# A change to a kernel

A Trainium2 kernel in raw Bass. Each change is traced through the code before it is run; then its result is given, and at the end why.

## The inputs

From the reference program:

~~~python
kernel_name = 'mk_xattn_seq_d1_seqx_r2_56a0f2'
~~~

The reference program's inputs, by name, type and shape:

~~~text
x: float32 [16, 256, 512]
ctx_1024: float32 [16, 256, 512]
L0_xattn_Wk: float32 [512, 512]
L0_xattn_bk: float32 [512]
L0_xattn_Wv: float32 [512, 512]
L0_xattn_bv: float32 [512]
L0_xattn_Wo: float32 [512, 512]
L0_xattn_bo: float32 [512]
L0_xattn_gammas: float32 [16, 1, 1]
L0_xattn_ln1_w: float32 [512]
L0_xattn_ln1_b: float32 [512]
L0_xattn_W1: float32 [2048, 512]
L0_xattn_b1: float32 [2048]
L0_xattn_W2: float32 [512, 2048]
L0_xattn_b2: float32 [512]
L0_xattn_ln2_w: float32 [512]
L0_xattn_ln2_b: float32 [512]
~~~

## The kernel

This version passes the check below. Parts that the changes do not touch are left out, as marked.

~~~python
from contextlib import ExitStack
import concourse.bass as bass
from concourse import mybir
F32 = mybir.dt.float32
F32R = mybir.dt.float32r
I32 = mybir.dt.int32
ALU = mybir.AluOpType
ACT = mybir.ActivationFunctionType
AX_X = mybir.AxisListType.X
P = 128
NEG = -1e32
EPS_LN = 1e-5
R_MAX = 132.54745276195996
R_TINY = 1e-30
def build(nc, x_rows, x_t, ctx_t, wk, bk, wv, bv, wo, bo, gammas, ln1_w, ln1_b,
          w1, b1, w2, b2, ln2_w, ln2_b, out):
    B, S, D = x_rows.shape
    H = gammas.shape[0]
    F = b1.shape[1] * P
    DK = D // H
    KT = D // P
    RT = S // P
    NQ = D // P
    HQ = P // DK
    FT = F // P
    SCALE = 1.0 / float(DK) ** 0.5
    assert RT == 2 and HQ == 4 and NQ == 4
    LATE, EARLY = S, P
    SPAN = LATE + EARLY
    BLK = SPAN + 2
    QW = HQ * BLK
    GR = 512
    GT = GR // P
    NG = B * S // GR
    x1_dram = nc.dram_tensor("x1_rows", (B * S, D), F32, kind="Internal").ap()
# ... lines 36 to 39 left out
    with ExitStack() as whole:
        def sem(name):
            return whole.enter_context(nc.semaphore(name))
        def tensor(stack, name, shape, dt=F32):
            return stack.enter_context(nc.sbuf_tensor(name, shape, dt))
        bank = [whole.enter_context(nc.psum_tensor(f"bank{i}", [P, 512], F32)) for i in range(8)]
# ... lines 46 to 61 left out
        zi_wide = tensor(ph1, "zi_wide", [P, 2, HQ, DK])
# ... lines 63 to 65 left out
        xrow = tensor(ph1, "xrow", [P, RT, D])
        u_sb = tensor(ph1, "u_sb", [P, RT, D])
# ... lines 68 to 74 left out
        m1, nm1, zi, gz, m2, nm2, z2 = (
            tensor(ph1, n, [P, NQ, HQ, 2]) for n in ("m1", "nm1", "zi", "gz", "m2", "nm2", "z2"))
# ... lines 77 to 109 left out
        wo_mm = sem("wo_mm")
# ... lines 111 to 115 left out
        s_ok = sem("s_ok")
        nm1_ok = sem("nm1_ok")
# ... lines 118 to 131 left out
        av_mm = sem("av_mm")
        zi2_ok = sem("zi2_ok")
        zi_row_ok = sem("zi_row_ok")
        wide_ok = sem("wide_ok")
# ... lines 136 to 139 left out
        u_ok = sem("u_ok")
# ... lines 141 to 171 left out
        s_bank, pt_bank, av_bank, pj_bank = bank[0:2], bank[2:5], bank[5], bank[6:8]
        y_bank, h_bank, xt_bank = bank[0:4], bank[4:6], bank[6:8]
        def head_block(c, h, late):
            at = h * BLK + (0 if late else LATE + 1)
            return at, at + (LATE if late else EARLY)
        def three_passes(pe, dst, a_hi, a_lo, b_hi, b_lo, start, stop):
            nc.tensor.matmul(dst, a_hi, b_hi, start=start, stop=False)
            nc.tensor.matmul(dst, a_hi, b_lo, start=False, stop=False)
            return nc.tensor.matmul(dst, a_lo, b_hi, start=False, stop=stop)
        def over_batches(engine, step):
            step(0, 0, True, False, False, True, True)
            step(1, 1, True, True, False, True, True)
            with engine.Fori(1, B // 2 - 1) as j:
                step(j * 2, 0, True, True, True, True, True)
                step(j * 2 + 1, 1, True, True, True, True, True)
            step(B - 2, 0, True, True, True, True, False)
            step(B - 1, 1, True, True, True, False, False)
            step(B, 0, False, True, True, False, False)
            step(B + 1, 1, False, False, True, False, False)
        def over_groups(engine, group):
            group(0, 0, True, False)
            with engine.Fori(1, NG // 2) as j:
                group(j * 2 - 1, 1, False, False)
                group(j * 2, 0, False, False)
            group(NG - 1, 1, False, True)
        carried = sem("carried")
        def alone(engine):
            engine.sem_inc(carried)
        block = whole.enter_context(nc.Block())
        @block.sync
        def _(sp):
# ... lines 203 to 209 left out
            sp.dma_start(bk_col[:], bk).then_inc(cons_in, 16)
            sp.dma_start(xrow[:], x_by_batch[0]).then_inc(xrow_in, 16)
            def inputs(i):
                sp.wait_ge(xc_lo_ok, 2 * i)
                alone(sp)
                sp.dma_start(x_raw[:], x_t[i]).then_inc(xraw_in, 16)
                sp.dma_start(c_raw[:], ctx_t[i]).then_inc(craw_in, 16)
            def queries(i, c):
                sp.wait_ge(qk_lo_ok, NQ * i + c + 1)
                for h in range(HQ):
                    rows = slice(DK * h, DK * h + DK)
                    sp.dma_start(q_alone[rows, c % 2, :, h].bitcast(F32),
                                 qk_parts[rows, c % 2, 0:2].bitcast(F32)).then_inc(q_in[c % 2], 16)
            def rows_of(i):
                sp.wait_ge(u_ok, RT * i)
                alone(sp)
                sp.dma_start(xrow[:], x_by_batch[i]).then_inc(xrow_in, 16)
            def step(i, slot, now, last, older, ahead, load):
                if now:
                    queries(i, 1)
                    queries(i, 2)
                    queries(i, 3)
                if load:
                    inputs(i + 2)
                if older and last:
                    rows_of(i - 1)
                if ahead:
                    queries(i + 1, 0)
                if older:
                    sp.wait_ge(x1_ok, i - 1)
                    alone(sp)
                    sp.dma_start(x1_by_batch[i - 2], u_sb[:]).then_inc(x1_out, 16)
            inputs(1)
            sp.wait_ge(const_ok, CONSTS)
# ... lines 244 to 258 left out
            def group(g, slot, first, last):
                sp.wait_ge(out_ok, g + 1)
                alone(sp)
                sp.dma_start(out_by_group[g], y_sb[:]).then_inc(out_st, 16)
                if not last:
                    sp.dma_start(x1[:, slot], x1_by_group[g + 2]).then_inc(x1_in[slot], 16)
            with sp.Fori(0, NG // 2 - 1) as j:
                group(j * 2, 0, False, False)
                group(j * 2 + 1, 1, False, False)
            group(NG - 2, 0, False, True)
            group(NG - 1, 1, False, True)
            sp.wait_ge(out_st, 16 * NG)
        @block.tensor
        def _(pe):
            def project_rows(i, t, now):
                if now and t == 0:
                    pe.wait_ge(v_ok, RT * i + 2)
                elif now:
                    pe.wait_ge(qk_lo_ok, NQ * i + 4)
                else:
                    pe.wait_ge(u_ok, RT * (i - 3) + t + 1)
                if t == 0:
                    pe.wait_ge(cc_lo_ok, NQ * (i - 2) + NQ)
                rows = slice(P * t, P * t + P)
                for k in range(KT):
                    mm = three_passes(pe, pj_bank[t][:], cc_hi[:, k, rows], cc_lo[:, k, rows],
                                      wo_hi[:, k], wo_lo[:, k], k == 0, k == KT - 1)
                mm.then_inc(wo_mm, 1)
            def values(i, t):
                pe.wait_ge(qk_lo_ok, NQ * i + 2 + t)
                rows = slice(P * t, P * t + P)
                for k in range(KT):
                    mm = three_passes(pe, pj_bank[1 - t][:], c_hi[:, k, rows], c_lo[:, k, rows],
                                      wv_hi[:, k], wv_lo[:, k], k == 0, k == KT - 1)
                mm.then_inc(v_mm, 1)
            def queries_keys(i, c, before):
# ... lines 295 to 298 left out
                elif before:
                    pe.wait_ge(u_ok, RT * (i - 3) + c + 1)
                elif isinstance(i, int) and i > 0:
                    if c == 0:
                        pe.wait_ge(v_ok, RT * i)
# ... lines 304 to 308 left out
                for n, (hi, lo) in enumerate(((x_hi, x_lo), (c_hi, c_lo))):
                    for k in range(KT):
                        mm = three_passes(pe, pj_bank[c % 2][:, n * S:(n + 1) * S], wk_hi[:, k, cols],
                                          wk_lo[:, k, cols], hi[:, k], lo[:, k], k == 0, k == KT - 1)
                mm.then_inc(qk_mm, 1)
            def scores(i, c, heads):
                if 0 in heads:
                    pe.wait_ge(q_in[c % 2], 128 * i + 64 * (c // 2 + 1))
                for h in heads:
                    n = HQ * c + h
                    if n >= 2 or not (isinstance(i, int) and i == 0):
                        pe.wait_ge(s_ok, 16 * i + n - 1)
                    dst = s_bank[h % 2]
                    q_hi, q_lo = q_alone[:, c % 2, 0, h], q_alone[:, c % 2, 1, h]
                    k_hi, k_lo = qk_parts[:, c % 2, 2], qk_parts[:, c % 2, 3]
                    three_passes(pe, dst[:, 0:LATE], q_hi[:, P:S], q_lo[:, P:S], k_hi, k_lo, True, True)
                    three_passes(pe, dst[:, LATE:SPAN], q_hi[:, 0:P], q_lo[:, 0:P],
                                 k_hi[:, P:S], k_lo[:, P:S], True, True).then_inc(s_mm, 1)
            def transposes(i, c):
                for n in range(3 * HQ):
                    h, piece = n // 3, n % 3
                    if piece == 0:
                        pe.wait_ge(p_ok, 16 * i + HQ * c + h + 1)
                    if n % 4 == 0 and (c > 0 or not (isinstance(i, int) and i == 0)):
                        pe.wait_ge(pt_ok, 12 * i + 3 * (c - 1) + n // 4 + 1)
                    at = (LATE, P, 0)[piece]
                    mm = nc.tensor.transpose(pt_bank[n // 4][:, P * (n % 4):P * (n % 4) + P],
                                             p_sb[:, h, at:at + P], ident[:])
                    if n % 4 == 3:
                        mm.then_inc(pt_mm, 1)
            def attend_quad(i, slot, c):
                pe.wait_ge(pt_ok, 12 * i + 3 * c + 3)
                if c == 0:
                    pe.wait_ge(v_ok, RT * i + RT)
                if c > 0 or not (isinstance(i, int) and i == 0):
                    pe.wait_ge(cc_ok, NQ * i + c)
                pe.wait_ge(wide_ok, NQ * i + c + 1)
                for t in range(RT):
                    at = S + P * (1 - t)
                    nc.tensor.matmul(av_bank[:, at:at + P], zi_wide[:, t].rearrange("p h d -> p (h d)"),
                                          ident[:], start=True, stop=True, skip_group_check=True)
                for part in range(2):
                    for h in range(HQ):
# ... lines 352 to 354 left out
                        if part == 0:
                            nc.tensor.matmul(av_bank[rows, 0:S], lhs, pt_sb[:, c % 2, h, 0:S],
                                             start=True, stop=False, skip_group_check=True)
                        else:
                            mm = nc.tensor.matmul(av_bank[rows, P:S], lhs, pt_sb[:, c % 2, h, S:SPAN],
                                             start=False, stop=True, skip_group_check=True)
                mm.then_inc(av_mm, 1)
            def step(i, slot, now, last, older, ahead, load):
                if now:
                    scores(i, 0, (2, 3))
                if older:
                    attend_quad(i - 2, slot, 3)
                if now:
                    queries_keys(i, 2, older)
                    values(i, 0)
                if last:
                    transposes(i - 1, 0)
                if now:
                    scores(i, 1, (0, 1))
                    values(i, 1)
                    scores(i, 1, (2, 3))
                    queries_keys(i, 3, older)
                if last:
                    attend_quad(i - 1, 1 - slot, 0)
                if older:
                    project_rows(i, 0, now)
                if last:
                    transposes(i - 1, 1)
                if now:
                    scores(i, 2, (0, 1))
                if older:
                    project_rows(i, 1, now)
                if now:
                    scores(i, 2, (2, 3))
                if last:
                    attend_quad(i - 1, 1 - slot, 1)
                if ahead:
                    queries_keys(i + 1, 0, older)
                if last:
                    transposes(i - 1, 2)
                if now:
                    scores(i, 3, (0, 1))
                    scores(i, 3, (2, 3))
                if last:
                    attend_quad(i - 1, 1 - slot, 2)
                    transposes(i - 1, 3)
                if ahead:
                    queries_keys(i + 1, 1, older)
                if ahead:
                    scores(i + 1, 0, (0, 1))
            pe.wait_ge(w_hi_ok, 3)
# ... lines 406 to 411 left out
            def turn_rows(g, slot, ks, first):
                for k in ks:
                    if k == 0:
                        pe.wait_ge(x1_in[slot], group_bytes(g, slot))
                    if first and k < 2:
                        pe.wait_ge(x1_out, 16 * B)
                    else:
# ... lines 419 to 424 left out
            def hidden(g, f, first):
                if f == 0:
                    pe.wait_ge(xt_hi_ok, KT * g + KT)
                    pe.wait_ge(xt_lo_ok, KT * g + KT)
                if f >= 2 or not first:
                    pe.wait_ge(h_ok, FT * g + f - 1)
                if first:
# ... lines 432 to 437 left out
            def add_hidden(g, f, first):
                pe.wait_ge(h_hi_ok, FT * g + f + 1)
                pe.wait_ge(h_lo_ok, FT * g + f + 1)
                for t in range(GT):
                    if f == 0 and not first:
                        pe.wait_ge(y_ok, GT * (g - 1) + t + 1)
                    rows = slice(P * t, P * t + P)
                    mm = three_passes(pe, y_bank[t][:], h_hi[:, f % 2, rows], h_lo[:, f % 2, rows],
                                      w2_hi[:, f], w2_lo[:, f], f == 0, f == FT - 1)
                mm.then_inc(y_step, 1)
            def group(g, slot, first, last):
                for f in range(FT):
                    hidden(g, f, first)
                    if f >= 1:
                        add_hidden(g, f - 1, first)
                if not last:
                    turn_rows(g + 1, 1 - slot, range(KT), False)
                add_hidden(g, FT - 1, first)
            turn_rows(0, 0, range(KT), True)
            over_groups(pe, group)
        @block.scalar
        def _(act):
# ... lines 460 to 463 left out
            def qk_high(i, c):
                act.wait_ge(qk_mm, NQ * i + c + 1)
                if c >= 2:
                    act.wait_ge(s_mm, 16 * i + HQ * (c - 1))
                elif not (isinstance(i, int) and i == 0):
                    act.wait_ge(s_mm, 16 * (i - 1) + HQ * (c + 3))
                nc.scalar.activation(qk_parts[:, c % 2, 0:4:2], pj_bank[c % 2][:].rearrange("p (n s) -> p n s", n=2),
                                     ACT.Identity, bias=bk_col[:, c:c + 1]).then_inc(qk_hi_ok, 1)
            def first_exp(i, c, last):
                act.wait_ge(nm1_ok, NQ * i + c + 1)
                if last:
                    act.wait_ge(p_ok, 16 * (i - 1) + HQ * c + HQ)
                for h in range(HQ):
                    for late in (True, False):
                        a, z = head_block(c, h, late)
                        src = s_sb[:, c, h, 0:LATE] if late else s_sb[:, c, h, LATE:SPAN]
                        t = 0 if late else 1
                        e = nc.scalar.activation(w_sb[:, c, a + 1:z + 1], src, ACT.Exp, scale=SCALE,
                                                 bias=nm1[:, c, h, t:t + 1])
                e.then_inc(e1_ok, 1)
            def roots(i, quads):
                for c in quads:
                    act.wait_ge(r_ok, NQ * i + c + 1)
                    nc.scalar.activation(w_sb[:, c], w_sb[:, c], ACT.Sqrt, bias=tiny[:]).then_inc(root_ok, 1)
            def effect(i, c):
                act.wait_ge(root_ok, NQ * i + c + 1)
                nc.scalar.activation(w_sb[:, c], w_sb[:, c], ACT.Exp, scale=-1.0).then_inc(te_ok, 1)
            def second_exp(i, c):
                act.wait_ge(nm2_ok, NQ * i + c + 1)
                for h in range(HQ):
                    if c >= 1 or not (isinstance(i, int) and i == 0):
                        act.wait_ge(pt_mm, 12 * i + 3 * (c - 1) + (1, 2, 3, 3)[h])
                    for late in (True, False):
                        a, z = head_block(c, h, late)
                        dst = p_sb[:, h, 0:LATE] if late else p_sb[:, h, LATE:SPAN]
                        t = 0 if late else 1
                        e = nc.scalar.activation(dst, w_sb[:, c, a:z], ACT.Exp, scale=SCALE,
                                                 bias=nm2[:, c, h, t:t + 1], accum_out=z2[:, c, h, t:t + 1])
                    e.then_inc(p_ok, 1)
            def turned(i, c):
                flat = pt_sb[:, c % 2].rearrange("p h s -> p (h s)")
                for n in range(3):
                    act.wait_ge(pt_mm, 12 * i + 3 * c + n + 1)
                    if n == 0 and (c >= 2 or not (isinstance(i, int) and i == 0)):
                        act.wait_ge(av_mm, NQ * i + c - 1)
                    nc.scalar.copy(flat[:, 512 * n:512 * n + 512], pt_bank[n][:]).then_inc(pt_ok, 1)
            def reciprocals(i, c):
                act.wait_ge(av_mm, NQ * i + c + 1)
                if c >= 2 or not (isinstance(i, int) and i == 0):
                    act.wait_ge(cc_lo_ok, NQ * i + c - 1)
                nc.scalar.copy(cc_sb[:, c % 2], av_bank[:, S:2 * S]).then_inc(zi_row_ok, 1)
            def step(i, slot, now, last, older, ahead, load):
                for c in range(NQ):
                    if last:
                        second_exp(i - 1, c)
                    if c == 3 and ahead:
                        qk_high(i + 1, 0)
                    if c == 0 and older:
                        reciprocals(i - 2, 3)
                    if c == 1 and last:
                        roots(i - 1, (2, 3))
                    if c == 1 and now:
                        qk_high(i, 3)
                    if c == 1 and last:
                        effect(i - 1, 2)
                        effect(i - 1, 3)
                    if c == 3 and now:
                        roots(i, (0, 1))
                        effect(i, 0)
                        effect(i, 1)
                    if c > 0 and last:
                        reciprocals(i - 1, c - 1)
                    if c == 3 and ahead:
                        qk_high(i + 1, 1)
                    if now:
                        first_exp(i, c, last)
                    if c == 0 and now:
                        qk_high(i, 2)
                    if last:
                        turned(i - 1, c)
# ... lines 544 to 548 left out
            def rows_high(g, first):
                for k in range(KT):
                    act.wait_ge(xt_mm, KT * g + k + 1)
                    if k == 0 and not first:
                        act.wait_ge(h_mm, FT * g)
                    nc.scalar.copy(xt_hi[:, k], xt_bank[k % 2][:]).then_inc(xt_hi_ok, 1)
            def group(g, slot, first, last):
                for f in range(FT):
                    act.wait_ge(h_mm, FT * g + f + 1)
                    if f >= 2 or not first:
                        act.wait_ge(h_lo_ok, FT * g + f - 1)
                    nc.scalar.activation(h_sb[:, f % 2], h_bank[f % 2][:], ACT.Relu,
                                         bias=b1_col[:, f:f + 1]).then_inc(h_ok, 1)
                    act.wait_ge(h_ok, FT * g + f + 1)
                    if f >= 2 or not first:
                        act.wait_ge(y_step, FT * g + f - 1)
                    nc.scalar.copy(h_hi[:, f % 2], h_sb[:, f % 2]).then_inc(h_hi_ok, 1)
                if not last:
                    rows_high(g + 1, False)
            rows_high(0, True)
            over_groups(act, group)
        @block.vector
        def _(dve):
            for n, hi in enumerate((wk_hi, wv_hi, wo_hi)):
                dve.wait_ge(wraw_in, 16 * 3)
                nc.vector.tensor_copy(hi[:].rearrange("p k n -> p (k n)"),
                                      s_sb_flat(s_sb)[:, n * KT * D:(n + 1) * KT * D]).then_inc(w_hi_ok, 1)
            def split_inputs(i, done):
                dve.wait_ge(xraw_in, 16 * i + 16)
                dve.wait_ge(craw_in, 16 * i + 16)
                if done:
                    dve.wait_ge(qk_mm, NQ * i)
                    dve.wait_ge(v_mm, RT * i)
                nc.vector.tensor_copy(x_hi[:], x_raw[:]).then_inc(xc_hi_ok, 1)
                nc.vector.tensor_copy(c_hi[:], c_raw[:]).then_inc(xc_hi_ok, 1)
            split_inputs(0, False)
            dve.wait_ge(cons_in, 16 * 6)
            chain = [0]
            def then(ins):
                chain[0] += 1
                ins.then_inc(gam_dve, 1)
                dve.wait_ge(gam_dve, chain[0])
            minus_abs, y, two_y, inv, z, zz, acc, sp = (g_tmp[:, n] for n in range(8))
            then(nc.vector.scalar_tensor_tensor(minus_abs, g_in[:], -1.0, g_in[:], ALU.mult, ALU.min))
            dve.wait_ge(gam_act, 1)
            then(nc.vector.tensor_scalar(two_y, y, 2.0, None, ALU.add))
            then(nc.vector.reciprocal(inv, two_y))
            then(nc.vector.tensor_tensor(z, y, inv, ALU.mult))
            then(nc.vector.tensor_tensor(zz, z, z, ALU.mult))
            then(nc.vector.tensor_scalar(acc, zz, 1.0 / 15, None, ALU.mult))
            for n in range(13, 1, -2):
                then(nc.vector.scalar_tensor_tensor(acc, acc, 1.0 / n, zz, ALU.add, ALU.mult))
            then(nc.vector.scalar_tensor_tensor(acc, acc, 1.0, z, ALU.add, ALU.mult))
            then(nc.vector.tensor_scalar(acc, acc, 2.0, None, ALU.mult))
            then(nc.vector.scalar_tensor_tensor(sp, g_in[:], 0.0, acc, ALU.max, ALU.add))
            for t in range(2):
                then(nc.vector.tensor_tensor(gamma2[:, :, t], sp, sp, ALU.mult))
            dve.wait_ge(const_ok, CONSTS)
            dve.wait_ge(w_lo_ok, 3)
            def qk_low(i, c):
                dve.wait_ge(qk_hi_ok, NQ * i + c + 1)
                src = pj_bank[c % 2][:].rearrange("p (n s) -> p n s", n=2)
                nc.vector.scalar_tensor_tensor(qk_parts[:, c % 2, 1:4:2], src, bk_col[:, c:c + 1],
                                               qk_parts[:, c % 2, 0:4:2].bitcast(F32), ALU.add,
                                               ALU.subtract).then_inc(qk_lo_ok, 1)
            def value_rows(i, slot, t, older):
                if older and t == 0:
                    dve.wait_ge(av_mm, NQ * (i - 2) + NQ)
                dve.wait_ge(v_mm, RT * i + t + 1)
                nc.vector.tensor_tensor(v_sb[:, slot, t], pj_bank[1 - t][:], bv_bc[:], ALU.add).then_inc(v_ok, 1)
            def mask_scores(i, c):
                for h in range(HQ):
                    dve.wait_ge(s_mm, 16 * i + HQ * c + h + 1)
                    alone(dve)
                    nc.vector.tensor_tensor_reduce(
                        out=s_sb[:, c, h, 0:LATE], in0=s_bank[h % 2][:, 0:LATE], in1=mask[:],
                        scale=1.0, scalar=NEG, op0=ALU.add, op1=ALU.max, accum_out=m1[:, c, h, 0:1])
                    nc.vector.tensor_tensor_reduce(
                        out=s_sb[:, c, h, LATE:SPAN], in0=s_bank[h % 2][:, LATE:SPAN], in1=mask[:, 0:EARLY],
                        scale=1.0, scalar=NEG, op0=ALU.add, op1=ALU.max,
                        accum_out=m1[:, c, h, 1:2]).then_inc(s_ok, 1)
                dve.wait_ge(s_ok, 16 * i + HQ * c + HQ)
                nc.vector.tensor_scalar(nm1[:, c], m1[:, c], -SCALE, None, ALU.mult).then_inc(nm1_ok, 1)
            def running_sums(i, c):
                dve.wait_ge(e1_ok, NQ * i + c + 1)
                blocks = w_sb[:, c].rearrange("p (h w) -> p h w", h=HQ)
                nc.vector.memset(blocks[:, :, 0:LATE + 2:LATE + 1], 0.0).then_inc(zero_ok, 1)
                dve.wait_ge(zero_ok, NQ * i + c + 1)
                nc.vector.tensor_tensor_scan(w_sb[:, c], carry[:], w_sb[:, c], 0.0,
                                             ALU.mult, ALU.add).then_inc(scan_ok, 1)
                dve.wait_ge(scan_ok, NQ * i + c + 1)
                nc.vector.reciprocal(zi[:, c], blocks[:, :, LATE:BLK:EARLY + 1]).then_inc(zi_ok, 1)
                dve.wait_ge(zi_ok, NQ * i + c + 1)
                nc.vector.tensor_tensor(gz[:, c], zi[:, c], gamma2[:, HQ * c:HQ * c + HQ],
                                        ALU.mult).then_inc(gz_ok, 1)
            def decay(i, c):
                dve.wait_ge(t_ok, NQ * i + c + 1)
                dve.wait_ge(gz_ok, NQ * i + c + 1)
                for h in range(HQ):
                    for t in range(2):
                        a, z = head_block(c, h, t == 0)
                        r = nc.vector.tensor_scalar(w_sb[:, c, a:z], w_sb[:, c, a:z], gz[:, c, h, t:t + 1],
                                                    R_MAX, ALU.mult, ALU.min)
                r.then_inc(r_ok, 1)
            def decayed_scores(i, c):
                dve.wait_ge(te_ok, NQ * i + c + 1)
                alone(dve)
                for h in range(HQ):
                    for t in range(2):
                        a, z = head_block(c, h, t == 0)
                        src = s_sb[:, c, h, 0:LATE] if t == 0 else s_sb[:, c, h, LATE:SPAN]
                        r = nc.vector.tensor_tensor_reduce(
                            out=w_sb[:, c, a:z], in0=w_sb[:, c, a:z], in1=src, scale=1.0, scalar=NEG,
                            op0=ALU.mult, op1=ALU.max, accum_out=m2[:, c, h, t:t + 1])
                r.then_inc(s2_ok, 1)
                dve.wait_ge(s2_ok, NQ * i + c + 1)
                nc.vector.tensor_scalar(nm2[:, c], m2[:, c], -SCALE, None, ALU.mult).then_inc(nm2_ok, 1)
            def totals(i, c):
                dve.wait_ge(p_ok, 16 * i + HQ * c + HQ)
                nc.vector.reciprocal(z2[:, c], z2[:, c]).then_inc(zi2_ok, 1)
                dve.wait_ge(zi2_ok, NQ * i + c + 1)
                nc.vector.tensor_copy(zi_wide[:].rearrange("p t h d -> p h t d"),
                                      z2[:, c].unsqueeze(3).broadcast_to([P, HQ, 2, DK])).then_inc(wide_ok, 1)
            def concat(i, c):
                dve.wait_ge(zi_row_ok, NQ * i + c + 1)
                nc.vector.tensor_tensor(cc_sb[:, c % 2], av_bank[:, 0:S], cc_sb[:, c % 2], ALU.mult).then_inc(cc_ok, 1)
            def residual(i):
                dve.wait_ge(xb_ok, i + 1)
                if not (isinstance(i, int) and i == 0):
                    dve.wait_ge(x1_out, 16 * i)
                for t in range(RT):
                    dve.wait_ge(wo_mm, RT * i + t + 1)
                    nc.vector.tensor_tensor(u_sb[:, t], pj_bank[t][:], xrow[:, t], ALU.add).then_inc(u_ok, 1)
            def moments(i):
                for t in range(RT):
                    dve.wait_ge(u_ok, RT * i + t + 1)
                    nc.vector.bn_stats(bn1[:, t], u_sb[:, t]).then_inc(bn1_ok, 1)
                for t in range(RT):
                    dve.wait_ge(bn1_ok, RT * i + t + 1)
                    alone(dve)
                    nc.vector.bn_aggr(mv1[:, t], bn1[:, t]).then_inc(mv1_ok, 1)
            def normalise(i):
                dve.wait_ge(rstd1_ok, i + 1)
                for t in range(RT):
                    nc.vector.tensor_scalar(u_sb[:, t], u_sb[:, t], mv1[:, t, 0:1], rstd1[:, t:t + 1],
                                            ALU.subtract, ALU.mult).then_inc(norm1_ok, 1)
            def step(i, slot, now, last, older, ahead, load):
                if now:
                    mask_scores(i, 0)
                    qk_low(i, 1)
                if last:
                    running_sums(i - 1, 3)
                    decayed_scores(i - 1, 1)
                if now:
                    qk_low(i, 2)
                if older:
                    concat(i - 2, 3)
                if now:
                    value_rows(i, slot, 0, older)
                if last:
                    decay(i - 1, 3)
                    totals(i - 1, 0)
                if now:
                    mask_scores(i, 1)
                    value_rows(i, slot, 1, older)
                    running_sums(i, 0)
                    qk_low(i, 3)
                if last:
                    concat(i - 1, 0)
                if ahead:
                    split_inputs(i + 1, True)
                if now:
                    decay(i, 0)
                if last:
                    totals(i - 1, 1)
                    decayed_scores(i - 1, 2)
                if now:
                    mask_scores(i, 2)
                    running_sums(i, 1)
                if older:
                    residual(i - 2)
                if last:
                    decayed_scores(i - 1, 3)
                    concat(i - 1, 1)
                if now:
                    decay(i, 1)
                if last:
                    totals(i - 1, 2)
                if now:
                    mask_scores(i, 3)
                if older:
                    moments(i - 2)
                if ahead:
                    qk_low(i + 1, 0)
                if now:
                    running_sums(i, 2)
                if older:
                    normalise(i - 2)
                if now:
                    decay(i, 2)
                if last:
                    concat(i - 1, 2)
                    totals(i - 1, 3)
                if now:
                    decayed_scores(i, 0)
            qk_low(0, 0)
            over_batches(dve, step)
            dve.wait_ge(x1_out, 16 * B)
            dve.wait_ge(ffc_in, 16 * 4)
            def weights_high(f):
                dve.wait_ge(ffw_in[f % 2], 32 * (f // 2 + 1))
                nc.vector.tensor_copy(w1_hi[:, f].rearrange("p k m -> p (k m)"), w_raw[:, f % 2, 0]).then_inc(ffw_hi_ok, 1)
                nc.vector.tensor_copy(w2_hi[:, f], w_raw[:, f % 2, 1]).then_inc(ffw_hi_ok, 1)
            def rows_low(g):
                for k in range(KT):
                    dve.wait_ge(xt_hi_ok, KT * g + k + 1)
                    nc.vector.tensor_tensor(xt_lo[:, k], xt_bank[k % 2][:], xt_hi[:, k].bitcast(F32),
                                            ALU.subtract).then_inc(xt_lo_ok, 1)
            def group(g, slot, first, last):
                for f in range(FT):
                    if first and f + 2 < FT:
                        weights_high(f + 2)
                    dve.wait_ge(h_hi_ok, FT * g + f + 1)
                    nc.vector.tensor_tensor(h_lo[:, f % 2], h_sb[:, f % 2], h_hi[:, f % 2].bitcast(F32),
                                            ALU.subtract).then_inc(h_lo_ok, 1)
                if not last:
                    rows_low(g + 1)
                dve.wait_ge(y_step, FT * g + FT)
                dve.wait_ge(xb2_ok, g + 1)
                if not first:
                    dve.wait_ge(out_st, 16 * g)
                for t in range(GT):
                    nc.vector.tensor_tensor(y_sb[:, t], y_bank[t][:], x1[:, slot, t], ALU.add).then_inc(y_ok, 1)
                for t in range(GT):
                    dve.wait_ge(y_ok, GT * g + t + 1)
                    nc.vector.bn_stats(bn2[:, t], y_sb[:, t]).then_inc(bn2_ok, 1)
                for t in range(GT):
                    dve.wait_ge(bn2_ok, GT * g + t + 1)
                    alone(dve)
                    nc.vector.bn_aggr(mv2[:, t], bn2[:, t]).then_inc(mv2_ok, 1)
                dve.wait_ge(rstd2_ok, g + 1)
                for t in range(GT):
                    nc.vector.tensor_scalar(y_sb[:, t], y_sb[:, t], mv2[:, t, 0:1], rstd2[:, t:t + 1],
                                            ALU.subtract, ALU.mult).then_inc(norm2_ok, 1)
            weights_high(0)
            weights_high(1)
# ... lines 795 to 797 left out
        def _(pool):
# ... lines 799 to 813 left out
            for n, (hi, lo) in enumerate(((wk_hi, wk_lo), (wv_hi, wv_lo), (wo_hi, wo_lo))):
                pool.wait_ge(w_hi_ok, n + 1)
                nc.gpsimd.tensor_tensor(lo[:].rearrange("p k n -> p (k n)"),
                                        s_sb_flat(s_sb)[:, n * KT * D:(n + 1) * KT * D],
                                        hi[:].rearrange("p k n -> p (k n)").bitcast(F32),
                                        ALU.subtract).then_inc(w_lo_ok, 1)
            def split_inputs(i):
                for n, (raw, hi, lo) in enumerate(((x_raw, x_hi, x_lo), (c_raw, c_hi, c_lo))):
                    pool.wait_ge(xc_hi_ok, 2 * i + n + 1)
                    nc.gpsimd.tensor_tensor(lo[:], raw[:], hi[:].bitcast(F32), ALU.subtract).then_inc(xc_lo_ok, 1)
            split_inputs(0)
            pool.wait_ge(const_ok, CONSTS)
            pool.wait_ge(cons_in, 16 * 6)
            def add_bias(i):
                pool.wait_ge(xrow_in, 16 * i + 16)
                nc.gpsimd.tensor_tensor(xrow[:], xrow[:], bo_bc[:].unsqueeze(1).broadcast_to([P, RT, D]),
                                        ALU.add).then_inc(xb_ok, 1)
            def times_distance(i, c):
                pool.wait_ge(scan_ok, NQ * i + c + 1)
                blocks = w_sb[:, c].rearrange("p (h w) -> p h w", h=HQ)
                nc.gpsimd.tensor_tensor(blocks[:, :, 0:LATE], blocks[:, :, 0:LATE],
                                        dist[:].unsqueeze(1).broadcast_to([P, HQ, LATE]), ALU.mult)
                nc.gpsimd.tensor_tensor(blocks[:, :, LATE + 1:BLK - 1], blocks[:, :, LATE + 1:BLK - 1],
                                        dist[:, 0:EARLY].unsqueeze(1).broadcast_to([P, HQ, EARLY]),
                                        ALU.mult).then_inc(t_ok, 1)
            def split_concat(i, c):
                pool.wait_ge(cc_ok, NQ * i + c + 1)
                if c == 0 and not (isinstance(i, int) and i == 0):
                    pool.wait_ge(wo_mm, RT * i)
                alone(pool)
                nc.gpsimd.tensor_copy(cc_hi[:, c], cc_sb[:, c % 2]).then_inc(cc_hi_ok, 1)
                pool.wait_ge(cc_hi_ok, NQ * i + c + 1)
                nc.gpsimd.tensor_tensor(cc_lo[:, c], cc_sb[:, c % 2], cc_hi[:, c].bitcast(F32),
                                        ALU.subtract).then_inc(cc_lo_ok, 1)
            def deviation(i):
                pool.wait_ge(mv1_ok, RT * i + RT)
                alone(pool)
                nc.gpsimd.tensor_scalar(rstd1[:], mv1[:, :, 1], EPS_LN, None, ALU.add).then_inc(ve1_ok, 1)
                pool.wait_ge(ve1_ok, i + 1)
                nc.gpsimd.tensor_tensor(rstd1[:], rstd1[:], half[:, 0:RT], ALU.pow).then_inc(rstd1_ok, 1)
            def scale_shift(i):
                pool.wait_ge(norm1_ok, RT * i + RT)
                nc.gpsimd.tensor_tensor(u_sb[:], u_sb[:], l1w_bc[:].unsqueeze(1).broadcast_to([P, RT, D]),
                                        ALU.mult).then_inc(scaled1_ok, 1)
                pool.wait_ge(scaled1_ok, i + 1)
                nc.gpsimd.tensor_tensor(u_sb[:], u_sb[:], l1b_bc[:].unsqueeze(1).broadcast_to([P, RT, D]),
                                        ALU.add).then_inc(x1_ok, 1)
            def step(i, slot, now, last, older, ahead, load):
                if last:
                    times_distance(i - 1, 3)
                if older:
                    split_concat(i - 2, 3)
                    add_bias(i - 2)
                if now:
                    times_distance(i, 0)
                if last:
                    split_concat(i - 1, 0)
                if ahead:
                    split_inputs(i + 1)
                if now:
                    times_distance(i, 1)
                if last:
                    split_concat(i - 1, 1)
                if older:
                    deviation(i - 2)
                if now:
                    times_distance(i, 2)
                if last:
                    split_concat(i - 1, 2)
                if older:
                    scale_shift(i - 2)
            over_batches(pool, step)
            pool.wait_ge(x1_out, 16 * B)
            pool.wait_ge(ffc_in, 16 * 4)
            def weights_low(f):
                pool.wait_ge(ffw_hi_ok, 2 * f + 2)
                nc.gpsimd.tensor_tensor(w1_lo[:, f].rearrange("p k m -> p (k m)"), w_raw[:, f % 2, 0],
                                        w1_hi[:, f].rearrange("p k m -> p (k m)").bitcast(F32),
                                        ALU.subtract).then_inc(ffw_lo_ok, 1)
                nc.gpsimd.tensor_tensor(w2_lo[:, f], w_raw[:, f % 2, 1], w2_hi[:, f].bitcast(F32),
                                        ALU.subtract).then_inc(ffw_lo_ok, 1)
            def group(g, slot, first, last):
                if first:
                    for f in range(2, FT):
                        weights_low(f)
                pool.wait_ge(xt_mm, KT * g + KT)
                nc.gpsimd.tensor_tensor(x1[:, slot], x1[:, slot], b2_bc[:].unsqueeze(1).broadcast_to([P, GT, D]),
                                        ALU.add).then_inc(xb2_ok, 1)
                pool.wait_ge(mv2_ok, GT * g + GT)
                alone(pool)
                nc.gpsimd.tensor_scalar(rstd2[:], mv2[:, :, 1], EPS_LN, None, ALU.add).then_inc(ve2_ok, 1)
                pool.wait_ge(ve2_ok, g + 1)
                nc.gpsimd.tensor_tensor(rstd2[:], rstd2[:], half[:], ALU.pow).then_inc(rstd2_ok, 1)
                pool.wait_ge(norm2_ok, GT * g + GT)
                nc.gpsimd.tensor_tensor(y_sb[:], y_sb[:], l2w_bc[:].unsqueeze(1).broadcast_to([P, GT, D]),
                                        ALU.mult).then_inc(scaled2_ok, 1)
                pool.wait_ge(scaled2_ok, g + 1)
                nc.gpsimd.tensor_tensor(y_sb[:], y_sb[:], l2b_bc[:].unsqueeze(1).broadcast_to([P, GT, D]),
                                        ALU.add).then_inc(out_ok, 1)
            weights_low(0)
            weights_low(1)
            over_groups(pool, group)
CONSTS = 11
def s_sb_flat(s_sb):
    return s_sb[:].rearrange("p c h w -> p (c h w)")
def group_bytes(g, slot):
    return 16 * (g // 2 + 1) if isinstance(g, int) else 8 * (g - slot) + 16
def kernel(**inputs):
    import numpy as np
    import concourse.bacc as bacc
    from concourse.bass_utils import run_bass_kernel_spmd
    a = {k.removeprefix("L0_xattn_"): np.asarray(v) for k, v in inputs.items()}
    x, ctx = a["x"], a["ctx_1024"]
    B, S, D = x.shape
    F = a["b1"].shape[0]
    kt, ft = D // P, F // P
    def features_first(t):
        return t.reshape(B, S, kt, P).transpose(0, 3, 2, 1)
    def weight(w):
        return w.reshape(w.shape[0], w.shape[1] // P, P).transpose(2, 1, 0)
# ... lines 934 to 943 left out
    aps = [nc.dram_tensor(k, v.shape, mybir.dt.from_np(v.dtype), kind="ExternalInput").ap()
           for k, v in arrays.items()]
    out = nc.dram_tensor("out", (B, S, D), F32, kind="ExternalOutput").ap()
# ... lines 947 to 950 left out
~~~

## The check

Each version is built for the chip and then run in the instruction-level simulator with its race detector on. The run must end, and the outputs must be finite and agree with the reference within bounds. A version can fail by a data race, a semaphore race, a deadlock, NaN or inf, wrong values, a read of memory that it has not written, or a refusal by the build. The simulator fills memory that was never written with NaN and refuses most reads of bytes that still belong to an earlier tile. The race detector takes semaphore waits and drains, with what follows from them, as order. Queue order serves between TensorE's matmuls and transposes, except in the row-tile case below; on another engine it does not order a compute instruction's write after an earlier compute instruction's read, whatever the distance. It also counts as data races, when nothing orders them, two engines on one PSUM bank and 32-partition quadrant, reads included; two matmuls from different row tiles of one tiling mode into one bank and quadrant; and two Pool instructions in which different Q7 cores both read or both write the same 16 partitions, the cores being counted from each operand's start partition. A wait on an engine's compute instruction covers its earlier compute instructions. Most reads of SBUF or PSUM bytes last written under another tensor's name are refused, padding included.

## Change 1, to the kernel above

~~~diff
--- before.py
+++ after.py
@@ -616,8 +616,8 @@
                     dve.wait_ge(av_mm, NQ * (i - 2) + NQ)
                 dve.wait_ge(v_mm, RT * i + t + 1)
                 nc.vector.tensor_tensor(v_sb[:, slot, t], pj_bank[1 - t][:], bv_bc[:], ALU.add).then_inc(v_ok, 1)
-            def mask_scores(i, c):
-                for h in range(HQ):
+            def mask_scores(i, c, heads):
+                for h in heads:
                     dve.wait_ge(s_mm, 16 * i + HQ * c + h + 1)
                     alone(dve)
                     nc.vector.tensor_tensor_reduce(
@@ -627,8 +627,9 @@
                         out=s_sb[:, c, h, LATE:SPAN], in0=s_bank[h % 2][:, LATE:SPAN], in1=mask[:, 0:EARLY],
                         scale=1.0, scalar=NEG, op0=ALU.add, op1=ALU.max,
                         accum_out=m1[:, c, h, 1:2]).then_inc(s_ok, 1)
-                dve.wait_ge(s_ok, 16 * i + HQ * c + HQ)
-                nc.vector.tensor_scalar(nm1[:, c], m1[:, c], -SCALE, None, ALU.mult).then_inc(nm1_ok, 1)
+                if HQ - 1 in heads:
+                    dve.wait_ge(s_ok, 16 * i + HQ * c + HQ)
+                    nc.vector.tensor_scalar(nm1[:, c], m1[:, c], -SCALE, None, ALU.mult).then_inc(nm1_ok, 1)
             def running_sums(i, c):
                 dve.wait_ge(e1_ok, NQ * i + c + 1)
                 blocks = w_sb[:, c].rearrange("p (h w) -> p h w", h=HQ)
@@ -667,18 +668,19 @@
                 dve.wait_ge(p_ok, 16 * i + HQ * c + HQ)
                 nc.vector.reciprocal(z2[:, c], z2[:, c]).then_inc(zi2_ok, 1)
                 dve.wait_ge(zi2_ok, NQ * i + c + 1)
+                if c > 0 or not (isinstance(i, int) and i == 0):
+                    dve.wait_ge(av_mm, NQ * i + c)
                 nc.vector.tensor_copy(zi_wide[:].rearrange("p t h d -> p h t d"),
                                       z2[:, c].unsqueeze(3).broadcast_to([P, HQ, 2, DK])).then_inc(wide_ok, 1)
             def concat(i, c):
                 dve.wait_ge(zi_row_ok, NQ * i + c + 1)
                 nc.vector.tensor_tensor(cc_sb[:, c % 2], av_bank[:, 0:S], cc_sb[:, c % 2], ALU.mult).then_inc(cc_ok, 1)
-            def residual(i):
+            def residual(i, t):
                 dve.wait_ge(xb_ok, i + 1)
-                if not (isinstance(i, int) and i == 0):
+                if t == 0 and not (isinstance(i, int) and i == 0):
                     dve.wait_ge(x1_out, 16 * i)
-                for t in range(RT):
-                    dve.wait_ge(wo_mm, RT * i + t + 1)
-                    nc.vector.tensor_tensor(u_sb[:, t], pj_bank[t][:], xrow[:, t], ALU.add).then_inc(u_ok, 1)
+                dve.wait_ge(wo_mm, RT * i + t + 1)
+                nc.vector.tensor_tensor(u_sb[:, t], pj_bank[t][:], xrow[:, t], ALU.add).then_inc(u_ok, 1)
             def moments(i):
                 for t in range(RT):
                     dve.wait_ge(u_ok, RT * i + t + 1)
@@ -694,7 +696,11 @@
                                             ALU.subtract, ALU.mult).then_inc(norm1_ok, 1)
             def step(i, slot, now, last, older, ahead, load):
                 if now:
-                    mask_scores(i, 0)
+                    mask_scores(i, 0, (0, 1))
+                if older:
+                    concat(i - 2, 2)
+                if now:
+                    mask_scores(i, 0, (2, 3))
                     qk_low(i, 1)
                 if last:
                     running_sums(i - 1, 3)
@@ -709,24 +715,29 @@
                     decay(i - 1, 3)
                     totals(i - 1, 0)
                 if now:
-                    mask_scores(i, 1)
+                    mask_scores(i, 1, range(HQ))
                     value_rows(i, slot, 1, older)
                     running_sums(i, 0)
                     qk_low(i, 3)
-                if last:
-                    concat(i - 1, 0)
+                if older:
+                    residual(i - 2, 0)
                 if ahead:
                     split_inputs(i + 1, True)
+                if last:
+                    concat(i - 1, 0)
                 if now:
                     decay(i, 0)
                 if last:
+                    decayed_scores(i - 1, 2)
+                if now:
+                    mask_scores(i, 2, (0, 1))
+                if last:
                     totals(i - 1, 1)
-                    decayed_scores(i - 1, 2)
-                if now:
-                    mask_scores(i, 2)
+                if older:
+                    residual(i - 2, 1)
+                if now:
+                    mask_scores(i, 2, (2, 3))
                     running_sums(i, 1)
-                if older:
-                    residual(i - 2)
                 if last:
                     decayed_scores(i - 1, 3)
                     concat(i - 1, 1)
@@ -735,20 +746,19 @@
                 if last:
                     totals(i - 1, 2)
                 if now:
-                    mask_scores(i, 3)
-                if older:
-                    moments(i - 2)
+                    mask_scores(i, 3, range(HQ))
                 if ahead:
                     qk_low(i + 1, 0)
                 if now:
                     running_sums(i, 2)
                 if older:
+                    moments(i - 2)
+                if last:
+                    totals(i - 1, 3)
+                if now:
+                    decay(i, 2)
+                if older:
                     normalise(i - 2)
-                if now:
-                    decay(i, 2)
-                if last:
-                    concat(i - 1, 2)
-                    totals(i - 1, 3)
                 if now:
                     decayed_scores(i, 0)
             qk_low(0, 0)
@@ -862,6 +872,7 @@
                 if last:
                     times_distance(i - 1, 3)
                 if older:
+                    split_concat(i - 2, 2)
                     split_concat(i - 2, 3)
                     add_bias(i - 2)
                 if now:
@@ -874,13 +885,10 @@
                     times_distance(i, 1)
                 if last:
                     split_concat(i - 1, 1)
+                if now:
+                    times_distance(i, 2)
                 if older:
                     deviation(i - 2)
-                if now:
-                    times_distance(i, 2)
-                if last:
-                    split_concat(i - 1, 2)
-                if older:
                     scale_shift(i - 2)
             over_batches(pool, step)
             pool.wait_ge(x1_out, 16 * B)
~~~

### Trace

1. Hunks, in the diff's order.
   - `mask_scores` takes `heads`. The nm1 tail runs only with head 3 (s_bank, s_sb, m1, nm1, s_ok, nm1_ok).
   - `totals` gains a wait on av_mm before the `zi_wide` copy.
   - `residual` handles one t. The x1_out wait is only at t=0 (pj_bank, xrow, u_sb, u_ok).
   - DVE step start: `concat(i - 2, 2)` sits between the two halves of `mask_scores(i, 0)`.
   - DVE middle: `residual(i - 2, 0)` comes before `split_inputs`; `concat(i - 1, 0)` after it; `decayed_scores(i - 1, 2)` earlier; `totals(i - 1, 1)` and `residual(i - 2, 1)` between the halves of `mask_scores(i, 2)`.
   - DVE end: `moments` after `running_sums(i, 2)`; `totals(i - 1, 3)` before `decay(i, 2)`; `normalise` after it; `concat(i - 1, 2)` gone.
   - Pool: `split_concat(·, 2)` moves to the next step; `deviation` follows `times_distance(i, 2)`.

2. Mask counts. Heads (0,1) then (2,3) make the same four s_ok increments, and nm1 runs once, after `dve.wait_ge(s_ok, 16 * i + HQ * c + HQ)`. Could PE need nm1 or all four heads sooner? `scores(i,0,(2,3))` waits s_ok 16i+1 and 16i+2, which heads 0 and 1 give. For c=2, `scores(i,2,(2,3))` waits 16i+9 and 16i+10, given by `mask_scores(i, 2, (0, 1))`. The counts close.

3. The moved concat for c=2: does PE deadlock? PE step i runs `scores(i,0,(2,3))`, then `attend_quad(i-2,3)`, which waits cc_ok ≥ 4(i-2)+3. DVE gives it after heads 0 and 1, whose s_mm comes from `scores(i+1,0,(0,1))` at the end of PE's previous step. `concat(i-2,2)` waits zi_row_ok 4(i-2)+3, from `reciprocals(i-1,2)` in ACT's previous step at c=3; that waits av_mm from `attend_quad(·,2)` of that PE step and cc_lo_ok 4(i-2)+1. Nothing reaches forward. Heads 2 and 3 need scores that PE issues ahead of the attend.

4. Does anything overwrite av_bank or cc_sb before the late concat and split?
   - av_bank: the next writer, `attend_quad(i-2,3)`, waits for that cc_ok.
   - cc_sb slot 0: the next writer is `reciprocals(i-1,0)`, with cc_lo_ok ≥ 4(i-1)-1 = 4(i-2)+3, that is `split_concat(i-2,2)` finished.
   - cc_sb slot 1: `reciprocals(i-2,3)` waits 4(i-2)+2, from the previous Pool step.
   - Pool step i runs `times_distance(i-1,3)`, `split_concat(i-2,2)`, then (·,3), so cc_lo_ok keeps its order. `cc_hi[:, 2]` is free since `split_concat(i-2,0)` waited `wo_mm, RT * i`.

5. zi_wide is one buffer. `concat(i-1,2)` used to stand before `totals(i-1,3)` and proved attend 2 complete. Is its loss covered? The new wait for c=3 is av_mm ≥ 4(i-1)+3, increment number 3 of the batch, made by the last matmul of `attend_quad(·,2)`. A wait on it covers the earlier zi_wide matmuls. For c=1 the wait is 4(i-1)+1, attend 0; for c=2 it is attend 1; for c=0 it is the previous batch's attend 3. Batch 0, c=0 has no earlier reader. The write-after-read is closed by `dve.wait_ge(av_mm, NQ * i + c)`.

6. Can that wait stall? `totals(i-1,3)` needs `attend_quad(i-1,2)`, which needs wide_ok 4(i-1)+3 and cc_ok 4(i-1)+2, both earlier on DVE, and pt_ok from ACT `turned(i-1,2)`. ACT's c=2 part needs nm2 from `decayed_scores(i-1,2)` and nm1 for c=2, both from earlier DVE work, and its own `reciprocals(i-1,1)`, which waits for PE's `attend_quad(i-1,1)` and Pool's `split_concat(i-2,3)`. On PE the scores for c=3 precede the attend; they need s_ok up to 16i+14, and `mask_scores(i,3)` is earlier on DVE. `second_exp(i-1,3)`, needed for p_ok, waits on transposes 2, issued before. `totals(i-1,1)` needs `attend_quad(i-1,0)`, which PE issues ahead of `project_rows(i,0)`; its wide_ok comes from `totals(i-1,0)`. No cycle.

7. `residual(i-2,0)` early. It waits xb_ok i-1, x1_out 16(i-2), wo_mm 2(i-2)+1.
   - wo_mm: `project_rows(i,0)` waits v_ok 2i+2 and cc_lo_ok 4(i-2)+4. `value_rows(i,·,1)` and both late concats are earlier on DVE, and Pool's splits wait for no later DVE work. `attend_quad(i-1,0)` before it needs only `totals(i-1,0)` and `turned(i-1,0)`, not `concat(i-1,0)`.
   - xb_ok: add_bias follows those splits; xrow was loaded in SP's previous step.
   - x1_out: batch i-3's store is in SP step i-1, whose waits are all met by step i-1 work: xc_lo_ok, u_ok 2(i-2), qk_lo_ok, x1_ok i-2.

8. `residual(i-2,1)` waits wo_mm 2(i-2)+2 from `project_rows(i,1)`. PE reaches it after `scores(i,2,(0,1))`, with qk_lo_ok 4i+4 already given. The mask half before it does not depend on it. pj_bank: `queries_keys(i+1,0)` waits u_ok 2(i-2)+1 and c=1 waits 2(i-2)+2, matching the per-t increments. Some lines of queries_keys are left out; the visible `elif before` covers this case. Dropping x1_out at t=1 is harmless, as DVE already waited for it at t=0.

9. Pool against `split_concat(i-1,0)`: it waits cc_ok 4(i-1)+1 and wo_mm 2(i-1), so `project_rows(i,1)`. DVE's `decay(i,0)` needs only `times_distance(i,0)`, placed before it. DVE first needs later Pool work at `decay(i,1)`, after both residuals and `concat(i-1,0)`. `reciprocals(i-1,2)` wants cc_lo_ok 4(i-1)+1, which this split gives. Pool proceeds.

10. `s_sb[:, 2]`: `mask_scores(i,2,(0,1))` writes what `decayed_scores(i-1,2)` reads on DVE. Queue order would not order it, but decayed_scores comes first and ends with `dve.wait_ge(s2_ok, NQ * i + c + 1)`. Closed. `mask_scores(i,3)` likewise follows `decayed_scores(i-1,3)`.

11. Moments and normalise: Pool `deviation(i-2)` follows `times_distance(i,2)`, whose scan is before moments on DVE. `decay(i,2)` needs only that times_distance. `normalise` waits rstd1_ok, which implies mv1_ok and so the bn_stats reads of u_sb. Rewriting mv1 next batch follows normalise through norm1_ok, x1_ok and the x1_out wait in residual. z2 is rewritten by `second_exp(i,c)` only after nm2_ok, which DVE raises after the totals copy.

12. Ends. Steps 0 and 1 have no older work. At step 2, x1_out is waited at 0. At step B `totals(B-1,3)` runs. Step B+1 does `concat(B-1,2)`, `concat(B-1,3)`, both residuals, moments and normalise; Pool does splits 2 and 3, bias, deviation and shift. Each quad and each t is handled once, so the final counts hold. No operand, shape or allocation is new.

13. Weighing: no fault was found in counts, cycles or buffer reuse. The riskiest access is the zi_wide rewrite for c=3 without the concat before it, and it is closed by `dve.wait_ge(av_mm, NQ * i + c)`. The forecast is a pass, with the remaining doubt on the long cross-engine chain.

Verdict before the run: it passes the check (chance of passing: 91 in 100).

### Result

The version passed the check.

## Why change 1 passed

A near version failed with a data race:

~~~text
RaceCondition: Single-core race (core 0)
WRITE(zi_wide) without proper synchronization with prior op READ(zi_wide) which is PE instruction #513, but this WRITE is only synchronized with PE instructions through #512.
Prior Instruction I-1016 :  PE Matmult wait:S[wide_ok]>=3 out=[dt.float32@bank5_set+384:[[512, 128], [1, 128]]] in=[dt.float32@ident_set:[[128, 128], [1, 128]], dt.float32@zi_wide_set:[[256, 128], [1, 128]]] start_tensor_calc=True stop_tensor_calc=True tile_size=(128, 128) tile_position=(0, 0) 
[cut]
~~~

From that version to this one:

~~~diff
--- before.py
+++ after.py
@@ -669,4 +669,6 @@
                 nc.vector.reciprocal(z2[:, c], z2[:, c]).then_inc(zi2_ok, 1)
                 dve.wait_ge(zi2_ok, NQ * i + c + 1)
+                if c > 0 or not (isinstance(i, int) and i == 0):
+                    dve.wait_ge(av_mm, NQ * i + c)
                 nc.vector.tensor_copy(zi_wide[:].rearrange("p t h d -> p h t d"),
                                       z2[:, c].unsqueeze(3).broadcast_to([P, HQ, 2, DK])).then_inc(wide_ok, 1)
@@ -722,8 +724,10 @@
                 if ahead:
                     split_inputs(i + 1, True)
+                if last:
+                    concat(i - 1, 0)
                 if now:
                     decay(i, 0)
                 if last:
-                    concat(i - 1, 0)
+                    decayed_scores(i - 1, 2)
                 if now:
                     mask_scores(i, 2, (0, 1))
@@ -732,6 +736,4 @@
                 if older:
                     residual(i - 2, 1)
-                if last:
-                    decayed_scores(i - 1, 2)
                 if now:
                     mask_scores(i, 2, (2, 3))
~~~

The weak point is the single buffer `zi_wide`. In the original, `concat(i - 1, 2)` stood just before `totals(i - 1, 3)`. Its wait on `zi_row_ok`, which follows `reciprocals` and its wait on `av_mm`, proved that `attend_quad(i - 1, 2)` had finished reading. The change moves that concat into the next step. The line that replaces it is `dve.wait_ge(av_mm, NQ * i + c)` before the copy. With c=3 it waits for the batch's third attend, whose increment sits on its last matmul, after both reads of `zi_wide`.

The near version moves the concat without that wait. Its message names a PE matmul with `wide_ok>=3` writing bank5+384. That is `attend_quad(0, 2)` at t=0, since `S + P * (1 - t)` is 384. The unordered write is likely the copy of `totals(0, 3)`. DVE knew PE only through #512, likely the last score matmul that `mask_scores(1, 3, range(HQ))` waited for, just before the attend. Quads 0 to 2 kept an earlier concat ahead of their copy.

The deciding rule is the check's: a write after another engine's read needs a semaphore wait that covers the read. The message applies it. The wait makes no cycle, because PE issues attend 2 on inputs that DVE supplied earlier.

On a chip. No chip run of this version is shown, and a pass in the simulator leaves that open.

The trace in hindsight. The forecast was right, and step 5 decided it: the lost concat, the c=3 count 4(i-1)+3 and the covering wait are the real cause.

Step 3 is false in "from `reciprocals(i-1,2)` in ACT's previous step": ACT's step i-1 calls `reciprocals(i-2,2)`, which gives zi_row_ok 4(i-2)+3. The same step is false in "`scores(i+1,0,(0,1))` at the end of PE's previous step": PE's step i-1 calls `scores(i,0,(0,1))`, whose s_mm heads 0 and 1 wait for. Neither slip changes the conclusion.

Step 7 is false in "needs only `totals(i-1,0)` and `turned(i-1,0)`": `attend_quad(i-1,0)` also waits v_ok 2(i-1)+2 and cc_ok 4(i-1), the latter from `concat(i-2,3)`. Both come earlier on DVE, so the conclusion holds.

Step 6 did not trace the new wait for c=0 and c=2. The pass settles that and the doubt about the long chain. Step 8 leaned in part on the left-out lines of `queries_keys`.

To carry over. When a consumer such as a concat is moved later past the rewrite of a single-buffered operand, check which wait had proved the other engine's reads complete, for each quad. Then check that a replacement wait reaches the last read without depending on later work of its own queue.
